# A change to a kernel

A Trainium2 kernel in raw Bass for eight cores. Each change is traced through the code before it is run; then its result is given, and at the end why.

## The inputs

From the reference program:

~~~python
kernel_name = 'mk_seq_postln_d1_jaxref_1024_4cdcf6'
def setup_inputs(seed: int = 0):
    np.random.seed(seed)
    _w = jnp.asarray
    def _L0_attn_setup():
        import jax, jax.numpy as jnp
        import numpy as np
        D_MODEL = 1024
        N_HEADS = 16
        def get_freqs(seq, n_dim):
            inv = 1.0 / 10000.0 ** (jnp.arange(0, n_dim, 2, dtype=jnp.float32) / n_dim)
            pos = jnp.arange(seq, dtype=jnp.float32)
            return pos[:, None] * inv[None, :]
        def rope(x, freq):
            xf = x.astype(jnp.float32)
            x1 = xf[..., 0::2]
            x2 = xf[..., 1::2]
            cos = jnp.cos(freq)[None, :, None, :]
            sin = jnp.sin(freq)[None, :, None, :]
            r1 = x1 * cos - x2 * sin
            r2 = x1 * sin + x2 * cos
            out = jnp.stack([r1, r2], axis=-1).reshape(x.shape)
            return out.astype(x.dtype)
        key = jax.random.key(seed)
        k1, k2, k3, k4, k5 = jax.random.split(key, 5)
        batch, seq = (2, 2048)
        x = jax.random.normal(k1, (batch, seq, D_MODEL), dtype=jnp.float16)
        scale = jnp.float16(0.02)
        qw = jax.random.normal(k2, (D_MODEL, D_MODEL), dtype=jnp.float16) * scale
        kw = jax.random.normal(k3, (D_MODEL, D_MODEL), dtype=jnp.float16) * scale
        vw = jax.random.normal(k4, (D_MODEL, D_MODEL), dtype=jnp.float16) * scale
        ow = jax.random.normal(k5, (D_MODEL, D_MODEL), dtype=jnp.float16) * scale
        return {'x': x, 'qw': qw, 'kw': kw, 'vw': vw, 'ow': ow}
    _L0_attn_in = _L0_attn_setup()
    def _L0_ffn_setup():
        import jax, jax.numpy as jnp
        import numpy as np
        H = 1024
        I = 4096
        E = 4
        LN_EPS = 1e-12
        def _layer_norm(x, gamma, beta, eps=LN_EPS):
            mu = jnp.mean(x, axis=-1, keepdims=True)
            var = jnp.mean(jnp.square(x - mu), axis=-1, keepdims=True)
            return (x - mu) * jax.lax.rsqrt(var + eps) * gamma + beta
        key = jax.random.key(seed)
        ks = jax.random.split(key, 8)
        B, S = (4, 512)
        scale = 0.02
        return {'hidden_states': jax.random.normal(ks[0], (B, S, H), jnp.float32), 'W_router': jax.random.normal(ks[1], (H, E), jnp.float32) * scale, 'W1': jax.random.normal(ks[2], (E, H, I), jnp.float32) * scale, 'b1': jax.random.normal(ks[3], (E, I), jnp.float32) * scale, 'Wo': jax.random.normal(ks[4], (I, H), jnp.float32) * scale, 'bo': jax.random.normal(ks[5], (H,), jnp.float32) * scale, 'ln_gamma': jnp.ones((H,), jnp.float32), 'ln_beta': jnp.zeros((H,), jnp.float32)}
    _L0_ffn_in = _L0_ffn_setup()
    _d = {
        "L0_attn_x": _L0_attn_in["x"],
        "L0_attn_qw": _L0_attn_in["qw"],
        "L0_attn_kw": _L0_attn_in["kw"],
        "L0_attn_vw": _L0_attn_in["vw"],
        "L0_attn_ow": _L0_attn_in["ow"],
        "L0_ffn_W_router": _L0_ffn_in["W_router"],
        "L0_ffn_W1": _L0_ffn_in["W1"],
        "L0_ffn_b1": _L0_ffn_in["b1"],
        "L0_ffn_Wo": _L0_ffn_in["Wo"],
        "L0_ffn_bo": _L0_ffn_in["bo"],
        "L0_ffn_ln_gamma": _L0_ffn_in["ln_gamma"],
        "L0_ffn_ln_beta": _L0_ffn_in["ln_beta"],
    }
    _x0 = _d["L0_attn_x"]
    _d["L0_attn_x"] = jax.random.normal(jax.random.fold_in(jax.random.key(seed), 1), (16, 2048, 1024), dtype=_x0.dtype)
    del _x0
    return _d
~~~

## The kernel

This version passes the check below. Parts that the changes do not touch are left out, as marked.

~~~python
import numpy as np
import concourse.bass as bass
import concourse.mybir as mybir
from concourse.bass_utils import run_bass_kernel_spmd
F32 = mybir.dt.float32
F16 = mybir.dt.float16
I32 = mybir.dt.int32
U8 = mybir.dt.uint8
AF = mybir.ActivationFunctionType
ALU = mybir.AluOpType
AX = mybir.AxisListType
D = 1024
S = 2048
NSEQ = 2
T = NSEQ * S
NT = T // 128
NH = 16
NCH = 8
TG = 512
NTG = S // TG
NP = NH // 2
NGR = NTG * NP
NE = 4
DFF = 4096
NIC = DFF // 128
SCALE = 1.0 / 32.0
MASKVAL = -60000.0
LN_EPS_OUT = 1e-5
LN_EPS_IN = 1e-12
NBIG = 16
NSMALL = 3
NB = NBIG + NSMALL
NST = 2 * NBIG + NSMALL
SLOTS = 128 * NST
CAP = 212832
# ... lines 36 to 39 left out
    def __init__(self, nc, base, lo, hi):
        self.nc, self.base, self.at, self.hi = nc, base, lo, hi
    def alloc(self, name, shape, dtype):
        per_part = int(np.prod(shape[1:])) * mybir.dt.size(dtype)
        h = self.nc.alloc_sbuf_tensor_at(name, list(shape), dtype, offset=self.base + self.at)
        self.at += (per_part + 31) // 32 * 32
        assert self.at <= self.hi, (name, self.at, self.hi)
        return h
def build():
    nc = bass.Bass("TRN2", target_bir_lowering=False)
    xT_d = nc.dram_tensor("xT", [D, T], F16, kind="ExternalInput").ap()
    xrows_d = nc.dram_tensor("xrows", [T, D], F16, kind="ExternalInput").ap()
    qw_d = nc.dram_tensor("qwq", [4, 128, NCH * 256], F16, kind="ExternalInput").ap()
    kw_d = nc.dram_tensor("kwq", [4, 128, NCH * 256], F16, kind="ExternalInput").ap()
    vw_d = nc.dram_tensor("vwh", [2, 128, NCH * 512], F16, kind="ExternalInput").ap()
    ow_d = nc.dram_tensor("oww", [D, D], F16, kind="ExternalInput").ap()
    wrb_d = nc.dram_tensor("wrb", [128, NE * D], F32, kind="ExternalInput").ap()
    w1_d = nc.dram_tensor("w1r", [NIC, 4, 128, 1024], F32, kind="ExternalInput").ap()
    b1_d = nc.dram_tensor("b1c", [128, 128], F32, kind="ExternalInput").ap()
    wo_d = nc.dram_tensor("wor", [NIC, 128, D], F32, kind="ExternalInput").ap()
    bo_d = nc.dram_tensor("bor", [128, D], F32, kind="ExternalInput").ap()
    gam_d = nc.dram_tensor("gamt", [128, D], F32, kind="ExternalInput").ap()
    bet_d = nc.dram_tensor("bett", [128, D], F32, kind="ExternalInput").ap()
    out_d = nc.dram_tensor("out", [T + SLOTS, D], F32, kind="ExternalOutput").ap()
    x1f_d = nc.dram_tensor("x1f", [T, D], F32, kind="Internal").ap()
    sums_d = nc.dram_tensor("sums", [2, 1024], F32, kind="Internal").ap()
    rec_d = nc.dram_tensor("recs", [2, 1024], F32, kind="Internal").ap()
    gd_d = nc.dram_tensor("gd", [NST, 128, NIC, 2, 128], F16, kind="Internal").ap()
# ... lines 68 to 70 left out
    cc_d = nc.inline_tensor(np.tile(np.cos(freq), (4, 1)).astype(np.float32), "cc_c")
    ss_d = nc.inline_tensor(np.tile(np.sin(freq), (4, 1)).astype(np.float32), "ss_c")
# ... lines 73 to 92 left out
    backing = nc.alloc_sbuf_tensor("backing", [128, CAP], U8)
    base = nc.lookup_mloc(backing).addr
    RP = Region(nc, base, 0, FREE0)
# ... lines 96 to 98 left out
    vec_s = RP.alloc("vecs", [128, 32], F32)
    eps5_s = RP.alloc("eps5", [128, 1], F32)
# ... lines 101 to 108 left out
    RA = Region(nc, base, FREE0, E0)
    qT_s = [RA.alloc(f"qT{p}", [128, S], F16) for p in range(NP)]
    kT_s = [RA.alloc(f"kT{p}", [128, S], F16) for p in range(NP)]
    vp_s = RA.alloc("vp", [128, 12 * 1040], F16)
    vf_s = RA.alloc("vf", [128, 4 * 1040], F32)
    RX = Region(nc, base, E0, E1)
    xts_s = RX.alloc("xts", [128, NCH * S], F16)
    rt1_s = RX.alloc("rt1", [128, 2 * TG], F32)
    RX = Region(nc, base, E1, CAP)
    wqk_s = [[RX.alloc(f"w{n}{i}", [128, NCH * 256], F16) for n in "qk"] for i in range(2)]
    wv_s = RX.alloc("wv", [128, NCH * 512], F16)
    ccs_s = RX.alloc("ccs", [128, S], F32)
    sss_s = RX.alloc("sss", [128, S], F32)
    rt2_s = RX.alloc("rt2", [128, 2 * TG], F32)
    ro_s = [RX.alloc(f"ro{n}", [128, 2 * S], F16) for n in "qk"]
    vst_s = [RX.alloc(f"vst{i}", [128, 512], F16) for i in range(2)]
    RE = Region(nc, base, E0, E1)
    e32_s = [RE.alloc(f"e32_{i}", [128, 1024], F32) for i in range(3)]
    ef_s = [RE.alloc(f"ef_{i}", [128, 1024], F32) for i in range(2)]
# ... lines 128 to 130 left out
    RE = Region(nc, base, E1, CAP)
    raw_s = [RE.alloc(f"raw{i}", [65, 1024], F32) for i in range(3)]
    bc_s = RE.alloc("bc", [64, 1024], F32)
    sq16a_s = nc.alloc_sbuf_tensor_at("sq16a", [128, D], F16, offset=base + RE.at)
    t32_s = RE.alloc("t32", [128, TG], F32)
    athi_s = [RE.alloc(f"athi{p}", [128, TG], F16) for p in range(NP)]
    atlo_s = [RE.alloc(f"atlo{p}", [128, TG], F16) for p in range(NP)]
    ow_s = RE.alloc("ow", [128, NP * D], F16)
    xrow_s = [RE.alloc(f"xrow{i}", [128, D], F16) for i in range(2)]
    z_s = [RE.alloc(f"z{i}", [128, D], F32) for i in range(2)]
    RF = Region(nc, base, FREE0, CAP)
# ... lines 142 to 158 left out
    RR = Region(nc, base, XL0, X1)
# ... lines 160 to 185 left out
    RX = Region(nc, base, X0, XL0)
    xr_s = [RX.alloc(f"xr{i}", [128, D], F32) for i in range(4)]
    RW = Region(nc, base, X0, X1)
# ... lines 189 to 198 left out
    PA = nc.alloc_psum_tensor("PA", [128, 2048], F32)
    PB = nc.alloc_psum_tensor("PB", [128, 1024], F32)
    PC = nc.alloc_psum_tensor("PC", [128, 1024], F32)
    def sem(name):
        return nc.alloc_semaphore(name=f"sem_{name}")
    d_const = sem("d_const")
    d_xts, d_cs, d_ow, d_wv = sem("d_xts"), sem("d_cs"), sem("d_ow"), sem("d_wv")
    d_wqk = [sem(f"d_wqk{i}") for i in range(2)]
    d_ro = [sem(f"d_ro{i}") for i in range(2)]
    d_xrow = [sem(f"d_xrow{i}") for i in range(2)]
    d_su, d_sl, d_rs, d_bc = sem("d_su"), sem("d_sl"), sem("d_rs"), sem("d_bc")
    d_x1st = [sem(f"d_x1st{i}") for i in range(2)]
# ... lines 211 to 222 left out
                                          sem("crow_k"))
    sc_t, exp_s, hi_s, lo_p, pv_t = (
        sem("sc_t"), sem("exp_s"), sem("hi_s"), sem("lo_p"), sem("pv_t"))
    raw_k, rc_v, mul_v, atl_v = sem("raw_k"), sem("rc_v"), sem("mul_v"), sem("atl_v")
    ow_t, z_v, ms_s, var_v, rt_s, x1_v = (sem("ow_t"), sem("z_v"), sem("ms_s"), sem("var_v"),
                                          sem("rt_s"), sem("x1_v"))
    lg_v, oh_v, rank_t, bin_v, rh_v, id_t, id_v = (
# ... lines 230 to 240 left out
    def group(s, g):
        return s * NGR + g
    def n_units(g):
        return 4 * (g // NP) + 4
    def unit0(s, g):
        qg, p = g // NP, g % NP
        return s * 320 + NP * 2 * qg * (qg + 1) + p * n_units(g)
    def unit_cols(g, kt):
        return max(0, kt - 4 * (g // NP)) * 128
    def split(n):
        return n % 4 != 3
    def splits(n):
        return n + 1 - (n + 1) // 4
    def split_unit(a):
        return a // 3 * 4 + a % 3
    def v_tile(kt):
        k, v = (splits(kt) - 1, vp_s) if split(kt) else (kt // 4, vf_s)
        return v[:, k * 1040:(k + 1) * 1040]
    def both(t):
        return t[:, :].rearrange("p (h c) -> p h c", h=2)
    TASKS = [(g, k) for g in range(NGR) for k in range(n_units(g))]
    def done_tasks(g, i):
        qg, m = g // NP, g % NP * n_units(g) + i
        return min(320, unit0(0, g) + i + 4 * qg + 8 + m // (8 * (qg + 1)))
    def tasks(g, i):
        return TASKS[done_tasks(g, i):done_tasks(g, i + 1)]
    def ready(g, i, after):
        m = unit0(0, g) + i - after
        if m < 0:
            return []
        gg, k = TASKS[m]
        return [a for a, b in tasks(gg, k) if b == n_units(a) - 1]
    def bursts(g):
        if g == NGR - 1:
            return NTG - 1
        return g // NP - 1 if g % NP == 2 and g > NP else None
    LAG = 3
    def kc(name):
        o, n = KO[name]
        return kc_s[:, o:o + n]
    def bin_tiles(b):
        return [2 * b, 2 * b + 1] if b < NBIG else [NBIG + b]
    def bin_cols(b):
        return (256 * b, 256) if b < NBIG else (256 * NBIG + 128 * (b - NBIG), 128)
    NG = NIC * NB
    def sync_prog(E):
        for dst, srcp in ((attc_s, att_d.ap()), (id32_s, id32_d.ap())):
            E.dma_start(out=dst[:], in_=srcp).then_inc(d_const, 16)
        def xts_load(s):
            E.dma_start(out=xts_s[:].rearrange("p (d t) -> p d t", d=NCH),
                        in_=xT_d[:, s * S:(s + 1) * S].rearrange("(d p) t -> p d t", p=128)
                        ).then_inc(d_xts, 16)
        def wqk_load(s, qd):
            if 4 * s + qd >= 2:
                E.wait_ge(proj_t, 32 * s + 8 * (qd - 1))
            for w, src in enumerate((qw_d, kw_d)):
                E.dma_start(out=wqk_s[qd % 2][w][:], in_=src[qd]).then_inc(d_wqk[qd % 2], 16)
        def rotated_out(s, qd, w):
            n = (s * 4 + qd) * 2 + w
            E.wait_ge(rope_v, 4 * (n + 1))
            for j in range(2):
                dst = (qT_s, kT_s)[w][2 * qd + j]
                for hh in range(2):
                    for eo in range(2):
                        r = 64 * j + 32 * hh
                        E.dma_start(out=dst[64 * hh + 32 * eo:64 * hh + 32 * eo + 32, :],
                                    in_=ro_s[w][r:r + 32, eo * S:(eo + 1) * S]
                                    ).then_inc(d_ro[w], 16)
        def sums_out(s, g):
            G = group(s, g)
            E.wait_ge(raw_k, G + 1)
            E.dma_start(out=sums_d[G % 2:G % 2 + 1, :], in_=raw_s[G % 3][64:65, :]).then_inc(d_su, 16)
            E.wait_ge(d_su, 16 * (G + 1))
            if G >= 2:
                E.wait_ge(rc_v, G - 1)
            E.dma_start(out=sm_in[G % 2][:],
                        in_=sums_d[G % 2:G % 2 + 1, :].rearrange("a (p c) -> (a p) c", c=8)
                        ).then_inc(d_sl, 16)
        def recips_back(s, g):
            G = group(s, g)
            E.wait_ge(rc_v, G + 1)
            E.dma_start(out=rec_d[G % 2:G % 2 + 1, :].rearrange("a (p c) -> (a p) c", c=8),
                        in_=sm_rc[G % 2][:]).then_inc(d_rs, 16)
            E.wait_ge(d_rs, 16 * (G + 1))
            if G:
                E.wait_ge(mul_v, G)
            E.dma_start(out=bc_s[:], in_=rec_d[G % 2:G % 2 + 1, :].broadcast_to([64, 1024])
                        ).then_inc(d_bc, 16)
        def residual_rows(s, k, half):
            for tt in (2 * half, 2 * half + 1):
                t = s * 16 + 4 * k + tt
                if t >= 2:
                    E.wait_ge(z_v, t - 1)
                E.dma_start(out=xrow_s[t % 2][:], in_=xrows_d[t * 128:(t + 1) * 128, :]
                            ).then_inc(d_xrow[t % 2], 16)
        for s in range(NSEQ):
            if s == 0:
                xts_load(0)
            else:
                E.wait_ge(pv_t, 320 * s)
                xts_load(s)
                for i in range(2):
                    E.wait_ge(d_x1st[i], 16 * 8 * s)
                E.wait_ge(ow_t, 16 * s)
            wqk_load(s, 0)
            E.dma_start(out=wv_s[:], in_=vw_d[0]).then_inc(d_wv, 16)
            for dst, srcp in ((ccs_s, cc_d.ap()), (sss_s, ss_d.ap())):
                E.dma_start(out=dst[:], in_=srcp).then_inc(d_cs, 16)
            wqk_load(s, 1)
            for qd in range(4):
                if qd in (1, 2):
# ... lines 352 to 363 left out
            E.dma_start(out=ow_s[:].rearrange("p (d t) -> p d t", d=NP),
                        in_=ow_d.rearrange("(d p) t -> p d t", p=128)).then_inc(d_ow, 16)
            for g in range(NGR):
                sums_out(s, g)
                if g % NP == 1 and g > NP:
                    residual_rows(s, g // NP - 1, 1)
                recips_back(s, g)
                if g % NP == 6:
                    residual_rows(s, g // NP, 0)
                elif g == NGR - 1:
                    residual_rows(s, NTG - 1, 1)
        for i in range(2):
            E.wait_ge(d_x1st[i], 16 * 8 * NSEQ)
        E.wait_ge(ow_t, 16 * NSEQ)
        E.wait_ge(z_v, 16 * NSEQ)
        for dst, srcp in ((wrb_s, wrb_d), (b1_s, b1_d), (kc_s, kc_d.ap()), (tri_s, tri_d.ap())):
            E.dma_start(out=dst[:], in_=srcp).then_inc(d_rc, 16)
        def w1_load(k):
            if k >= 2:
                E.wait_ge(sll_v, 2 * (k - 1))
            E.dma_start(out=stage_s[k % 2][:], in_=w1_d[k // 4, k % 4]).then_inc(d_slab[k % 2], 16)
# ... lines 385 to 420 left out
        for dst, srcp in ((gam_s, gam_d), (bet_s, bet_d)):
# ... lines 422 to 424 left out
    def pool_prog(E):
        def lows(s, g, kt):
            n = unit0(s, g) + kt
            if split(n):
                a = splits(n) - 1
                c0 = unit_cols(g, kt)
                E.wait_ge(exp_s, n + 1)
                E.wait_ge(hi_s, a + 1)
                if a >= 3:
                    E.wait_ge(pv_t, split_unit(a - 3) + 1)
                E.tensor_tensor(both(elo_s[a % 3])[:, :, c0:512], both(e32_s[a % 3])[:, :, c0:512],
                                both(ehi_s[a % 3])[:, :, c0:512], ALU.subtract).then_inc(lo_p, 1)
        for s in range(NSEQ):
            E.wait_ge(vproj_t, 32 * (s + 1))
            E.wait_ge(rope_v, 32 * (s + 1))
            for g in range(NGR):
                for kt in range(n_units(g)):
                    lows(s, g, kt)
                if bursts(g) is not None:
                    for tt in range(4):
                        t = s * 16 + bursts(g) * 4 + tt
                        E.wait_ge(x1_v, t + 1)
                        E.dma_start(out=x1f_d[t * 128:(t + 1) * 128, :],
                                    in_=z_s[t % 2][:]).then_inc(d_x1st[t % 2], 16)
        def row_gather(st):
            E.indirect_dma_start(
                rows_s[st % 2][:], None, x1f_d[:, :],
                IndirectOffsetOnAxis(idg_s[:, st:st + 1], 0)).then_inc(d_rows[st % 2], 16)
        def bin_gather(b):
            for st in bin_tiles(b):
                if st >= 2:
                    E.wait_ge(tr_t, st - 1)
                row_gather(st)
        def g_store(ic, b):
            G = ic * NB + b
            t0, n = bin_tiles(b)[0], len(bin_tiles(b))
            E.wait_ge(gl_v, G + 1)
            E.dma_start(out=gd_d[t0:t0 + n, :, ic].rearrange("t p h c -> p t (h c)"),
                        in_=gst_s[G % 3][:, 0:256 * n].rearrange("p (t x) -> p t x", t=n)
                        ).then_inc(d_gst[G % 3], 16)
# ... lines 465 to 476 left out
        E.dma_start(out=bo_s[:], in_=bo_d).then_inc(d_bo, 16)
# ... lines 478 to 480 left out
        def out_scatter(st):
            E.wait_ge(out_v, st + 1)
            E.indirect_dma_start(
                out_d[:, :], IndirectOffsetOnAxis(ids_s[:, st:st + 1], 0),
                y_s[st % 2][:], None).then_inc(d_out[st % 2], 16)
# ... lines 486 to 503 left out
    def tensor_prog(E):
        E.wait_ge(d_const, 16 * 2)
        def qk_task(s, qd, w, tg):
            u = s * 32 + qd * 8 + w * 4 + tg
            ps = PA[:, (u % 2) * 1024:(u % 2) * 1024 + 1024]
            if w == 0 and tg == 0:
                E.wait_ge(d_wqk[qd % 2], 32 * (2 * s + qd // 2 + 1))
            if u >= 2:
                E.wait_ge(rope_rd, u - 1)
            for dc in range(NCH):
                rhs = xts_s[:, dc * S + tg * TG:dc * S + (tg + 1) * TG]
                for eo in range(2):
                    mm = E.matmul(ps[:, eo * 512:(eo + 1) * 512],
                                  wqk_s[qd % 2][w][:, dc * 256 + eo * 128:dc * 256 + eo * 128 + 128],
                                  rhs, start=(dc == 0), stop=(dc == NCH - 1))
            mm.then_inc(proj_t, 1)
        def v_task(s, half, tt):
            u = s * 32 + half * 16 + tt
            ps = PB[:, (u % 2) * 512:(u % 2) * 512 + 512]
            if tt == 0:
                E.wait_ge(d_wv, 16 * (2 * s + half + 1))
            if u >= 2:
                E.wait_ge(vev_s, u - 1)
            for dc in range(NCH):
                mm = E.matmul(ps, xts_s[:, dc * S + tt * 128:dc * S + (tt + 1) * 128],
                              wv_s[:, dc * 512:(dc + 1) * 512],
                              start=(dc == 0), stop=(dc == NCH - 1))
            mm.then_inc(vproj_t, 1)
        def max_task(s, g, k):
            G, qg, p = group(s, g), g // NP, g % NP
# ... lines 534 to 549 left out
        def shift_rows(s, g):
            G = group(s, g)
            E.wait_ge(negc_v, G + 1)
            if G:
                E.wait_ge(crow_k, 2 * G)
            for h in range(2):
                for j in range(4):
                    mm = E.matmul(PB[96:97, 512 * h + 128 * j:512 * h + 128 * j + 128],
                                  negc_s[:, 4 * h + j:4 * h + j + 1], id16_s,
                                  start=True, stop=True)
            mm.then_inc(crow_t, 1)
# ... lines 561 to 607 left out
        def values_back(s, g, i, first):
            while i < LAG and g > first:
                g, i = g - 1, i + n_units(g - 1)
            if i >= LAG:
                values(s, g, i - LAG)
        def output_part(tt, ps, pairs):
            for c in pairs:
                for lo in range(2):
                    at = (atlo_s if lo else athi_s)[c][:, tt * 128:(tt + 1) * 128]
                    for jg in range(2):
                        mm = E.matmul(ps[:, jg * 512:(jg + 1) * 512], at,
                                      ow_s[:, c * D + jg * 512:c * D + (jg + 1) * 512],
                                      start=(c == 0 and lo == 0), stop=(c == NP - 1 and lo == 1))
            return mm
        def output_rows(s, g, k, first):
            last = unit0(s, g) + n_units(g)
            t = s * 16 + 4 * k
            early = NP if k < NTG - 1 else NP - 3
            E.wait_ge(atl_v, group(s, NP * k) + early)
            E.wait_ge(d_ow, 16 * (s + 1))
            E.wait_ge(mx_v, s * 320 + done_tasks(g, n_units(g)))
            mm = output_part(0, PC, range(early))
            if k < NTG - 1:
                mm.then_inc(ow_t, 1)
            for i in range(n_units(g), n_units(g) + LAG):
                values_back(s, g, i, first)
            E.wait_ge(exp_s, last)
            E.wait_ge(hi_s, splits(last - 1))
            if k < NTG - 1:
# ... lines 637 to 639 left out
                output_part(3, PC, range(NP)).then_inc(ow_t, 1)
                E.wait_ge(z_v, t + 3)
            else:
                output_part(1, PA[:, 0:1024], range(early))
                output_part(2, PA[:, 1024:2048], range(early))
                E.wait_ge(raw_k, group(s, g) + 1)
                output_part(3, PB, range(early))
                E.wait_ge(atl_v, group(s, g) + 1)
                for tt, ps in enumerate((PC[:, :], PA[:, 0:1024], PA[:, 1024:2048], PB[:, :])):
                    output_part(tt, ps, range(early, NP)).then_inc(ow_t, 1)
        for s in range(NSEQ):
            if s > 0:
                E.wait_ge(z_v, 16 * s)
                E.wait_ge(raw_k, NGR * s)
            E.wait_ge(d_xts, 16 * (s + 1))
            for qd in range(4):
                for w in range(2):
                    for tg in range(NTG):
# ... lines 658 to 696 left out
        def bin_transposes(b):
            for st in bin_tiles(b):
                PX = (PB, PC)[st % 2]
                E.wait_ge(d_rows[st % 2], 16 * (st // 2 + 1))
                if st >= 2:
                    E.wait_ge(trl_v, st - 1)
                for c in range(NCH):
                    mm = E.transpose(PX[:, c * 128:(c + 1) * 128],
                                     rows_s[st % 2][:, c * 128:(c + 1) * 128], id32_s[:])
                mm.then_inc(tr_t, 1)
# ... lines 707 to 712 left out
        for ic in range(NIC):
# ... lines 714 to 716 left out
            for b in range(NB):
                G = ic * NB + b
# ... lines 719 to 769 left out
    def scalar_prog(E):
        E.wait_ge(k_eps, 1)
        def exps(s, g, kt):
            n = unit0(s, g) + kt
            c0 = unit_cols(g, kt)
            ps = both(PA[:, (n % 2) * 1024:(n % 2) * 1024 + 1024])[:, :, c0:512]
            E.wait_ge(sc_t, n + 1)
            if split(n):
                a = splits(n) - 1
                if a >= 3:
                    E.wait_ge(lo_p, a - 2)
                E.activation(both(e32_s[a % 3])[:, :, c0:512], ps, AF.Exp,
                             scale=SCALE).then_inc(exp_s, 1)
                if a >= 3:
                    E.wait_ge(pv_t, split_unit(a - 3) + 1)
                E.activation(both(ehi_s[a % 3])[:, :, c0:512], ps, AF.Exp,
                             scale=SCALE).then_inc(hi_s, 1)
            else:
                if n >= 8:
                    E.wait_ge(pv_t, n - 7)
                E.activation(both(ef_s[n // 4 % 2])[:, :, c0:512], ps, AF.Exp,
                             scale=SCALE).then_inc(exp_s, 1)
        def result_out(s, g):
            G = group(s, g)
            E.wait_ge(pv_t, unit0(s, g) + n_units(g))
            if G >= 3:
                E.wait_ge(mul_v, G - 2)
            E.activation(raw_s[G % 3][:], PB[0:65, :], AF.Copy).then_inc(raw_k, 1)
        def shift_out(s, g):
            G = group(s, g)
            E.wait_ge(crow_t, G + 1)
            for h in range(2):
                E.activation(crow_s[G % 3][64 * h:64 * h + 1, :],
                             PB[96:97, 512 * h:512 * h + 512], AF.Copy).then_inc(crow_k, 1)
        for s in range(NSEQ):
            if s > 0:
                E.wait_ge(pv_t, 320 * s)
            for half in range(2):
                for tt in range(16):
# ... lines 809 to 828 left out
            for g in range(NGR):
                nu = n_units(g)
                for i in range(nu):
                    exps(s, g, i)
                    for a in ready(g, i, 3):
                        shift_out(s, a)
                    if i == LAG - 1 and g > first:
                        result_out(s, g - 1)
                if bursts(g) is not None:
                    result_out(s, g)
                    first = g + 1
                    for tt in range(4):
                        t = s * 16 + bursts(g) * 4 + tt
                        E.wait_ge(z_v, t + 1)
                        E.activation(sq16a_s[:], z_s[t % 2][:], AF.Square,
                                     accum_out=vec_s[:, 10:11])
                        E.mul(vec_s[:, 1:2], vec_s[:, 8:9], 1.0 / D)
                        E.drain()
                        E.square(vec_s[:, 2:3], vec_s[:, 1:2]).then_inc(ms_s, 1)
                        E.wait_ge(var_v, t + 1)
                        E.activation(vec_s[:, 4:5], vec_s[:, 3:4], AF.Sqrt,
                                     bias=eps5_s[:]).then_inc(rt_s, 1)
        def w1_high(ic):
            if ic >= 2:
                E.wait_ge(ff_t, (ic - 1) * NB)
            for dc in range(NCH):
                k = ic * 4 + dc // 2
                E.wait_ge(d_slab[k % 2], 16 * (k // 2 + 1))
                E.activation(w1t_s[ic % 2][2 * dc][:],
                             stage_s[k % 2][:, dc % 2 * 512:dc % 2 * 512 + 512],
                             AF.Copy).then_inc(slh_s, 1)
        def high_rows(b):
            for st in bin_tiles(b):
                PX = (PB, PC)[st % 2]
                E.wait_ge(tr_t, st + 1)
                E.activation(xh_all[:, :, st * 128:(st + 1) * 128],
                             PX[:, :].rearrange("p (d c) -> p d c", c=128),
                             AF.Copy).then_inc(trh_s, 1)
# ... lines 867 to 870 left out
        for ic in range(NIC):
            if ic + 1 < NIC and ic:
                w1_high(ic + 1)
            for b in range(NB):
                if ic == 0 and b + 1 < NB:
                    high_rows(b + 1)
                G = ic * NB + b
# ... lines 878 to 916 left out
        def te(t):
            return t[:].rearrange("p (t e) -> p t e", e=NE)
        def per_e(ap):
            return ap.unsqueeze(1).broadcast_to([128, NT, NE])
# ... lines 921 to 938 left out
        E.tensor_tensor(te(ge_s), te(ge_s), per_e(kc("first")), ALU.mult)
# ... lines 940 to 1033 left out
        def edges(lo, hi, first, last, got, wrk):
            n = hi - lo
            num = kc("bins")[:, lo:hi].unsqueeze(2).broadcast_to([128, n, NE])
            E.tensor_tensor(got[:, lo:hi], num, first.unsqueeze(1).broadcast_to([128, n, NE]),
                            ALU.is_ge)
            E.tensor_tensor(wrk[:, lo:hi], num, last.unsqueeze(1).broadcast_to([128, n, NE]),
                            ALU.is_lt)
            E.drain()
            E.tensor_tensor(got[:, lo:hi], got[:, lo:hi], wrk[:, lo:hi], ALU.mult)
            E.drain()
# ... lines 1044 to 1083 left out
    def vector_prog(E):
# ... lines 1085 to 1087 left out
        def rotate(s, qd, w, tg):
            u = s * 32 + qd * 8 + w * 4 + tg
            ps = both(PA[:, (u % 2) * 1024:(u % 2) * 1024 + 1024])
            cols = slice(tg * TG, (tg + 1) * TG)
            E.wait_ge(proj_t, u + 1)
            E.tensor_tensor(both(rt1_s), ps, ccs_s[:, cols].unsqueeze(1).broadcast_to([128, 2, TG]),
                            ALU.mult)
            E.tensor_tensor(both(rt2_s), ps, sss_s[:, cols].unsqueeze(1).broadcast_to([128, 2, TG]),
# ... lines 1096 to 1104 left out
        def max_part(s, g, k):
            qg = g // NP
            j, ch = k // (qg + 1), k % (qg + 1)
            w = 512 if ch < qg else 128 * (j + 1)
            n = unit0(s, g) + k
            E.wait_ge(mx_t, n + 1)
            E.tensor_reduce(mxc_s[g % 2][:].rearrange("p (h j c) -> p h j c", h=2, j=4)[:, :, j, ch],
                            both(PC)[:, :, 0:w], AX.X, ALU.max).then_inc(mx_v, 1)
        def max_all(s, g):
            G = group(s, g)
            E.drain()
            if G:
                E.wait_ge(crow_t, G)
            E.tensor_reduce(negc_s[:].rearrange("p (h j) -> p h j", h=2),
                            mxc_s[g % 2][:].rearrange("p (h j c) -> p h j c", h=2, j=4)[:, :, :, 0:g // NP + 1],
                            AX.X, ALU.max, negate=True).then_inc(negc_v, 1)
            E.drain()
        def reciprocals(s, g):
            G = group(s, g)
            E.wait_ge(d_sl, 16 * (G + 1))
            if G >= 2:
                E.wait_ge(d_rs, 16 * (G - 1))
            E.reciprocal(sm_rc[G % 2][:], sm_in[G % 2][:]).then_inc(rc_v, 1)
        def normalize(s, g, step):
            G, p = group(s, g), g % NP
            raw = raw_s[G % 3]
            if step == 0:
                E.wait_ge(d_bc, 16 * (G + 1))
                E.tensor_tensor(t32_s[0:64, :], raw[0:64, 0:512], bc_s[:, 0:512], ALU.mult)
            elif step == 1:
                E.tensor_tensor(t32_s[64:128, :], raw[0:64, 512:1024], bc_s[:, 512:1024],
                                ALU.mult).then_inc(mul_v, 1)
                E.drain()
            elif step == 2:
                if g >= NP:
                    E.wait_ge(ow_t, s * 16 + 4 * (g // NP))
                E.tensor_copy(athi_s[p][:], t32_s[:])
                E.drain()
            else:
                E.tensor_tensor(atlo_s[p][:], t32_s[:], athi_s[p][:],
                                ALU.subtract).then_inc(atl_v, 1)
                E.drain()
        def residual_norm(s, k):
            for tt in range(4):
                t = s * 16 + k * 4 + tt
                z = z_s[t % 2]
                ps = (PC[:, :], PA[:, 0:1024], PA[:, 1024:2048], PC[:, :] if k < NTG - 1 else PB[:, :])[tt]
                E.wait_ge(ow_t, t + 1)
                E.wait_ge(d_xrow[t % 2], 16 * (t // 2 + 1))
                if t >= 2:
                    E.wait_ge(d_x1st[t % 2], 16 * (t // 2))
                E.scalar_tensor_tensor(z[:], ps, 1.0, xrow_s[t % 2][:], ALU.mult, ALU.add,
                                       accum_out=vec_s[:, 8:9]).then_inc(z_v, 1)
                E.wait_ge(ms_s, t + 1)
                E.scalar_tensor_tensor(vec_s[:, 3:4], vec_s[:, 10:11], 1.0 / D, vec_s[:, 2:3],
                                       ALU.mult, ALU.subtract).then_inc(var_v, 1)
                E.drain()
                E.wait_ge(rt_s, t + 1)
                E.reciprocal(vec_s[:, 5:6], vec_s[:, 4:5])
                E.drain()
                E.tensor_scalar(z[:], z[:], vec_s[:, 1:2], vec_s[:, 5:6], ALU.subtract,
                                ALU.mult).then_inc(x1_v, 1)
        for s in range(NSEQ):
            E.wait_ge(d_cs, 32 * (s + 1))
            for qd in range(4):
                for w in range(2):
                    for tg in range(NTG):
# ... lines 1172 to 1184 left out
            for g in range(NGR):
                nu = n_units(g)
                for i in range(nu):
# ... lines 1188 to 1190 left out
                            max_all(s, a)
                    if i == 0 and g >= 2:
                        reciprocals(s, g - 2)
                    if i < 4 and g >= 3:
                        normalize(s, g - 3, i)
                if g == NGR - 1:
                    for a in (g - 2, g - 1, g):
                        if a > g - 2:
                            reciprocals(s, a)
                        for step in range(4):
                            normalize(s, a, step)
                if bursts(g) is not None:
                    residual_norm(s, bursts(g))
        route(E)
        def w1_low(ic):
            if ic >= 2:
                E.wait_ge(ff_t, (ic - 1) * NB)
            for dc in range(NCH):
                E.wait_ge(slh_s, ic * NCH + dc + 1)
                E.tensor_tensor(w1t_s[ic % 2][2 * dc + 1][:],
                                stage_s[(ic * 4 + dc // 2) % 2][:, dc % 2 * 512:dc % 2 * 512 + 512],
                                w1t_s[ic % 2][2 * dc][:], ALU.subtract).then_inc(sll_v, 1)
        def low_rows(b):
            for st in bin_tiles(b):
                PX = (PB, PC)[st % 2]
                E.wait_ge(trh_s, st + 1)
                E.tensor_tensor(xl_all[:, :, st * 128:(st + 1) * 128],
                                PX[:, :].rearrange("p (d c) -> p d c", c=128),
                                xh_all[:, :, st * 128:(st + 1) * 128],
                                ALU.subtract).then_inc(trl_v, 1)
        w1_low(0)
        low_rows(0)
        for ic in range(NIC):
            if ic + 1 < NIC and ic:
                w1_low(ic + 1)
            for b in range(NB):
                if ic == 0 and b + 1 < NB:
                    low_rows(b + 1)
                G = ic * NB + b
# ... lines 1230 to 1272 left out
        def _(eng):
            sync_prog(eng)
        @block.gpsimd
        def _(eng):
            pool_prog(eng)
        @block.tensor
        def _(eng):
            tensor_prog(eng)
        @block.scalar
        def _(eng):
            scalar_prog(eng)
        @block.vector
        def _(eng):
            vector_prog(eng)
# ... lines 1287 to 1301 left out
    for qd in range(4):
# ... lines 1303 to 1308 left out
    def by_columns(w, n):
        return np.ascontiguousarray(
            w.reshape(NCH, 128, D // n, n).transpose(2, 1, 0, 3).reshape(D // n, 128, NCH * n))
# ... lines 1312 to 1336 left out
def kernel(**inputs):
    in_maps = _stage_inputs(inputs)
    nc = build()
    res = run_bass_kernel_spmd(nc, in_maps, core_ids=list(range(8)))
    out = np.concatenate([np.asarray(r["out"])[:T] for r in res.results], axis=0)
    return out.reshape(16, 2048, 1024).astype(np.float32)
~~~

## The check

Each version is built for the chip and then run in the instruction-level simulator with its race detector on. The run must end, and the outputs must be finite and agree with the reference within bounds. A version can fail by a data race, a semaphore race, a deadlock, NaN or inf, wrong values, a read of memory that it has not written, or a refusal by the build. The simulator fills memory that was never written with NaN and refuses most reads of bytes that still belong to an earlier tile.

## Change 1, to the kernel above

~~~diff
--- before.py
+++ after.py
@@ -112,16 +112,18 @@
     vp_s = RA.alloc("vp", [128, 12 * 1040], F16)
     vf_s = RA.alloc("vf", [128, 4 * 1040], F32)
     RX = Region(nc, base, E0, E1)
-    xts_s = RX.alloc("xts", [128, NCH * S], F16)
+    xts_s = [RX.alloc("xts0", [128, NCH * TG], F16)]
+    wqk_s = [[RX.alloc(f"w{n}0", [128, NCH * 256], F16) for n in "qk"]]
+    wv_s = RX.alloc("wv", [128, NCH * 512], F16)
     rt1_s = RX.alloc("rt1", [128, 2 * TG], F32)
+    rt2_s = RX.alloc("rt2", [128, 2 * TG], F32)
+    vst_s = [RX.alloc(f"vst{i}", [128, 512], F16) for i in range(2)]
     RX = Region(nc, base, E1, CAP)
-    wqk_s = [[RX.alloc(f"w{n}{i}", [128, NCH * 256], F16) for n in "qk"] for i in range(2)]
-    wv_s = RX.alloc("wv", [128, NCH * 512], F16)
+    xts_s += [RX.alloc(f"xts{i}", [128, NCH * TG], F16) for i in range(1, NTG)]
+    wqk_s += [[RX.alloc(f"w{n}1", [128, NCH * 256], F16) for n in "qk"]]
     ccs_s = RX.alloc("ccs", [128, S], F32)
     sss_s = RX.alloc("sss", [128, S], F32)
-    rt2_s = RX.alloc("rt2", [128, 2 * TG], F32)
     ro_s = [RX.alloc(f"ro{n}", [128, 2 * S], F16) for n in "qk"]
-    vst_s = [RX.alloc(f"vst{i}", [128, 512], F16) for i in range(2)]
     RE = Region(nc, base, E0, E1)
     e32_s = [RE.alloc(f"e32_{i}", [128, 1024], F32) for i in range(3)]
     ef_s = [RE.alloc(f"ef_{i}", [128, 1024], F32) for i in range(2)]
@@ -202,7 +204,9 @@
     def sem(name):
         return nc.alloc_semaphore(name=f"sem_{name}")
     d_const = sem("d_const")
-    d_xts, d_cs, d_ow, d_wv = sem("d_xts"), sem("d_cs"), sem("d_ow"), sem("d_wv")
+    d_xts = [sem(f"d_xts{i}") for i in range(NTG)]
+    d_cs = [sem(f"d_cs{i}") for i in range(NTG)]
+    d_ow, d_wv = sem("d_ow"), sem("d_wv")
     d_wqk = [sem(f"d_wqk{i}") for i in range(2)]
     d_ro = [sem(f"d_ro{i}") for i in range(2)]
     d_xrow = [sem(f"d_xrow{i}") for i in range(2)]
@@ -223,7 +227,8 @@
                                           sem("crow_k"))
     sc_t, exp_s, hi_s, lo_p, pv_t = (
         sem("sc_t"), sem("exp_s"), sem("hi_s"), sem("lo_p"), sem("pv_t"))
-    raw_k, rc_v, mul_v, atl_v = sem("raw_k"), sem("rc_v"), sem("mul_v"), sem("atl_v")
+    raw_k, rc_v, mul_p, ath_p, atl_p = (sem("raw_k"), sem("rc_v"), sem("mul_p"), sem("ath_p"),
+                                        sem("atl_p"))
     ow_t, z_v, ms_s, var_v, rt_s, x1_v = (sem("ow_t"), sem("z_v"), sem("ms_s"), sem("var_v"),
                                           sem("rt_s"), sem("x1_v"))
     lg_v, oh_v, rank_t, bin_v, rh_v, id_t, id_v = (
@@ -286,15 +291,31 @@
     def sync_prog(E):
         for dst, srcp in ((attc_s, att_d.ap()), (id32_s, id32_d.ap())):
             E.dma_start(out=dst[:], in_=srcp).then_inc(d_const, 16)
-        def xts_load(s):
-            E.dma_start(out=xts_s[:].rearrange("p (d t) -> p d t", d=NCH),
-                        in_=xT_d[:, s * S:(s + 1) * S].rearrange("(d p) t -> p d t", p=128)
-                        ).then_inc(d_xts, 16)
+        def xts_load(s, tg):
+            c = s * S + tg * TG
+            E.dma_start(out=xts_s[tg][:].rearrange("p (d t) -> p d t", d=NCH),
+                        in_=xT_d[:, c:c + TG].rearrange("(d p) t -> p d t", p=128)
+                        ).then_inc(d_xts[tg], 16)
+        def angles(tg):
+            for dst, srcp in ((ccs_s, cc_d.ap()), (sss_s, ss_d.ap())):
+                E.dma_start(out=dst[:, tg * TG:(tg + 1) * TG],
+                            in_=srcp[:, tg * TG:(tg + 1) * TG]).then_inc(d_cs[tg], 16)
         def wqk_load(s, qd):
             if 4 * s + qd >= 2:
                 E.wait_ge(proj_t, 32 * s + 8 * (qd - 1))
             for w, src in enumerate((qw_d, kw_d)):
                 E.dma_start(out=wqk_s[qd % 2][w][:], in_=src[qd]).then_inc(d_wqk[qd % 2], 16)
+        def first_loads(s):
+            if s:
+                E.wait_ge(pv_t, 320 * s)
+            wqk_load(s, 0)
+            xts_load(s, 0)
+            E.dma_start(out=wv_s[:], in_=vw_d[0]).then_inc(d_wv, 16)
+        def x1_out(s, k):
+            for t in range(s * 16 + 4 * k, s * 16 + 4 * k + 4):
+                E.wait_ge(x1_v, t + 1)
+                E.dma_start(out=x1f_d[t * 128:(t + 1) * 128, :],
+                            in_=z_s[t % 2][:]).then_inc(d_x1st[t % 2], 16)
         def rotated_out(s, qd, w):
             n = (s * 4 + qd) * 2 + w
             E.wait_ge(rope_v, 4 * (n + 1))
@@ -323,7 +344,7 @@
                         in_=sm_rc[G % 2][:]).then_inc(d_rs, 16)
             E.wait_ge(d_rs, 16 * (G + 1))
             if G:
-                E.wait_ge(mul_v, G)
+                E.wait_ge(mul_p, G)
             E.dma_start(out=bc_s[:], in_=rec_d[G % 2:G % 2 + 1, :].broadcast_to([64, 1024])
                         ).then_inc(d_bc, 16)
         def residual_rows(s, k, half):
@@ -335,17 +356,15 @@
                             ).then_inc(d_xrow[t % 2], 16)
         for s in range(NSEQ):
             if s == 0:
-                xts_load(0)
+                first_loads(0)
             else:
-                E.wait_ge(pv_t, 320 * s)
-                xts_load(s)
                 for i in range(2):
                     E.wait_ge(d_x1st[i], 16 * 8 * s)
                 E.wait_ge(ow_t, 16 * s)
-            wqk_load(s, 0)
-            E.dma_start(out=wv_s[:], in_=vw_d[0]).then_inc(d_wv, 16)
-            for dst, srcp in ((ccs_s, cc_d.ap()), (sss_s, ss_d.ap())):
-                E.dma_start(out=dst[:], in_=srcp).then_inc(d_cs, 16)
+            for tg in range(NTG):
+                if tg:
+                    xts_load(s, tg)
+                angles(tg)
             wqk_load(s, 1)
             for qd in range(4):
                 if qd in (1, 2):
@@ -367,11 +386,15 @@
                 sums_out(s, g)
                 if g % NP == 1 and g > NP:
                     residual_rows(s, g // NP - 1, 1)
+                    x1_out(s, g // NP - 1)
                 recips_back(s, g)
                 if g % NP == 6:
                     residual_rows(s, g // NP, 0)
                 elif g == NGR - 1:
+                    if s + 1 < NSEQ:
+                        first_loads(s + 1)
                     residual_rows(s, NTG - 1, 1)
+                    x1_out(s, NTG - 1)
         for i in range(2):
             E.wait_ge(d_x1st[i], 16 * 8 * NSEQ)
         E.wait_ge(ow_t, 16 * NSEQ)
@@ -434,18 +457,39 @@
                     E.wait_ge(pv_t, split_unit(a - 3) + 1)
                 E.tensor_tensor(both(elo_s[a % 3])[:, :, c0:512], both(e32_s[a % 3])[:, :, c0:512],
                                 both(ehi_s[a % 3])[:, :, c0:512], ALU.subtract).then_inc(lo_p, 1)
+        def normalize(s, g, step):
+            G, p = group(s, g), g % NP
+            raw = raw_s[G % 3]
+            if step == 0:
+                E.wait_ge(d_bc, 16 * (G + 1))
+                if G:
+                    E.wait_ge(atl_p, G)
+                E.tensor_tensor(t32_s[0:64, :], raw[0:64, 0:512], bc_s[:, 0:512], ALU.mult)
+            elif step == 1:
+                E.drain()
+                E.tensor_tensor(t32_s[64:128, :], raw[0:64, 512:1024], bc_s[:, 512:1024],
+                                ALU.mult).then_inc(mul_p, 1)
+                E.wait_ge(mul_p, G + 1)
+            elif step == 2:
+                if g >= NP:
+                    E.wait_ge(ow_t, s * 16 + 4 * (g // NP))
+                E.tensor_copy(athi_s[p][:], t32_s[:]).then_inc(ath_p, 1)
+            else:
+                E.wait_ge(ath_p, G + 1)
+                E.tensor_tensor(atlo_s[p][:], t32_s[:], athi_s[p][:],
+                                ALU.subtract).then_inc(atl_p, 1)
         for s in range(NSEQ):
             E.wait_ge(vproj_t, 32 * (s + 1))
             E.wait_ge(rope_v, 32 * (s + 1))
             for g in range(NGR):
                 for kt in range(n_units(g)):
                     lows(s, g, kt)
-                if bursts(g) is not None:
-                    for tt in range(4):
-                        t = s * 16 + bursts(g) * 4 + tt
-                        E.wait_ge(x1_v, t + 1)
-                        E.dma_start(out=x1f_d[t * 128:(t + 1) * 128, :],
-                                    in_=z_s[t % 2][:]).then_inc(d_x1st[t % 2], 16)
+                    if kt < 4 and g >= 3:
+                        normalize(s, g - 3, kt)
+                if g == NGR - 1:
+                    for a in (g - 2, g - 1, g):
+                        for step in range(4):
+                            normalize(s, a, step)
         def row_gather(st):
             E.indirect_dma_start(
                 rows_s[st % 2][:], None, x1f_d[:, :],
@@ -508,10 +552,12 @@
             ps = PA[:, (u % 2) * 1024:(u % 2) * 1024 + 1024]
             if w == 0 and tg == 0:
                 E.wait_ge(d_wqk[qd % 2], 32 * (2 * s + qd // 2 + 1))
+            if qd == 0 and w == 0:
+                E.wait_ge(d_xts[tg], 16 * (s + 1))
             if u >= 2:
                 E.wait_ge(rope_rd, u - 1)
             for dc in range(NCH):
-                rhs = xts_s[:, dc * S + tg * TG:dc * S + (tg + 1) * TG]
+                rhs = xts_s[tg][:, dc * TG:(dc + 1) * TG]
                 for eo in range(2):
                     mm = E.matmul(ps[:, eo * 512:(eo + 1) * 512],
                                   wqk_s[qd % 2][w][:, dc * 256 + eo * 128:dc * 256 + eo * 128 + 128],
@@ -525,7 +571,8 @@
             if u >= 2:
                 E.wait_ge(vev_s, u - 1)
             for dc in range(NCH):
-                mm = E.matmul(ps, xts_s[:, dc * S + tt * 128:dc * S + (tt + 1) * 128],
+                c = dc * TG + tt % 4 * 128
+                mm = E.matmul(ps, xts_s[tt // 4][:, c:c + 128],
                               wv_s[:, dc * 512:(dc + 1) * 512],
                               start=(dc == 0), stop=(dc == NCH - 1))
             mm.then_inc(vproj_t, 1)
@@ -623,7 +670,7 @@
             last = unit0(s, g) + n_units(g)
             t = s * 16 + 4 * k
             early = NP if k < NTG - 1 else NP - 3
-            E.wait_ge(atl_v, group(s, NP * k) + early)
+            E.wait_ge(atl_p, group(s, NP * k) + early)
             E.wait_ge(d_ow, 16 * (s + 1))
             E.wait_ge(mx_v, s * 320 + done_tasks(g, n_units(g)))
             mm = output_part(0, PC, range(early))
@@ -644,14 +691,13 @@
                 output_part(2, PA[:, 1024:2048], range(early))
                 E.wait_ge(raw_k, group(s, g) + 1)
                 output_part(3, PB, range(early))
-                E.wait_ge(atl_v, group(s, g) + 1)
+                E.wait_ge(atl_p, group(s, g) + 1)
                 for tt, ps in enumerate((PC[:, :], PA[:, 0:1024], PA[:, 1024:2048], PB[:, :])):
                     output_part(tt, ps, range(early, NP)).then_inc(ow_t, 1)
         for s in range(NSEQ):
             if s > 0:
                 E.wait_ge(z_v, 16 * s)
                 E.wait_ge(raw_k, NGR * s)
-            E.wait_ge(d_xts, 16 * (s + 1))
             for qd in range(4):
                 for w in range(2):
                     for tg in range(NTG):
@@ -793,7 +839,7 @@
             G = group(s, g)
             E.wait_ge(pv_t, unit0(s, g) + n_units(g))
             if G >= 3:
-                E.wait_ge(mul_v, G - 2)
+                E.wait_ge(mul_p, G - 2)
             E.activation(raw_s[G % 3][:], PB[0:65, :], AF.Copy).then_inc(raw_k, 1)
         def shift_out(s, g):
             G = group(s, g)
@@ -801,6 +847,15 @@
             for h in range(2):
                 E.activation(crow_s[G % 3][64 * h:64 * h + 1, :],
                              PB[96:97, 512 * h:512 * h + 512], AF.Copy).then_inc(crow_k, 1)
+        def layer_norm(s, k, tt):
+            t = s * 16 + k * 4 + tt
+            E.wait_ge(z_v, t + 1)
+            E.activation(sq16a_s[:], z_s[t % 2][:], AF.Square, accum_out=vec_s[:, 10:11])
+            E.mul(vec_s[:, 1:2], vec_s[:, 8:9], 1.0 / D)
+            E.drain()
+            E.square(vec_s[:, 2:3], vec_s[:, 1:2]).then_inc(ms_s, 1)
+            E.wait_ge(var_v, t + 1)
+            E.activation(vec_s[:, 4:5], vec_s[:, 3:4], AF.Sqrt, bias=eps5_s[:]).then_inc(rt_s, 1)
         for s in range(NSEQ):
             if s > 0:
                 E.wait_ge(pv_t, 320 * s)
@@ -830,6 +885,8 @@
                 nu = n_units(g)
                 for i in range(nu):
                     exps(s, g, i)
+                    if g == first and g and i == 0:
+                        layer_norm(s, bursts(g - 1), 3)
                     for a in ready(g, i, 3):
                         shift_out(s, a)
                     if i == LAG - 1 and g > first:
@@ -837,17 +894,8 @@
                 if bursts(g) is not None:
                     result_out(s, g)
                     first = g + 1
-                    for tt in range(4):
-                        t = s * 16 + bursts(g) * 4 + tt
-                        E.wait_ge(z_v, t + 1)
-                        E.activation(sq16a_s[:], z_s[t % 2][:], AF.Square,
-                                     accum_out=vec_s[:, 10:11])
-                        E.mul(vec_s[:, 1:2], vec_s[:, 8:9], 1.0 / D)
-                        E.drain()
-                        E.square(vec_s[:, 2:3], vec_s[:, 1:2]).then_inc(ms_s, 1)
-                        E.wait_ge(var_v, t + 1)
-                        E.activation(vec_s[:, 4:5], vec_s[:, 3:4], AF.Sqrt,
-                                     bias=eps5_s[:]).then_inc(rt_s, 1)
+                    for tt in range(3 if g < NGR - 1 else 4):
+                        layer_norm(s, bursts(g), tt)
         def w1_high(ic):
             if ic >= 2:
                 E.wait_ge(ff_t, (ic - 1) * NB)
@@ -1089,6 +1137,8 @@
             u = s * 32 + qd * 8 + w * 4 + tg
             ps = both(PA[:, (u % 2) * 1024:(u % 2) * 1024 + 1024])
             cols = slice(tg * TG, (tg + 1) * TG)
+            if qd == 0 and w == 0:
+                E.wait_ge(d_cs[tg], 32 * (s + 1))
             E.wait_ge(proj_t, u + 1)
             E.tensor_tensor(both(rt1_s), ps, ccs_s[:, cols].unsqueeze(1).broadcast_to([128, 2, TG]),
                             ALU.mult)
@@ -1125,25 +1175,6 @@
             if G >= 2:
                 E.wait_ge(d_rs, 16 * (G - 1))
             E.reciprocal(sm_rc[G % 2][:], sm_in[G % 2][:]).then_inc(rc_v, 1)
-        def normalize(s, g, step):
-            G, p = group(s, g), g % NP
-            raw = raw_s[G % 3]
-            if step == 0:
-                E.wait_ge(d_bc, 16 * (G + 1))
-                E.tensor_tensor(t32_s[0:64, :], raw[0:64, 0:512], bc_s[:, 0:512], ALU.mult)
-            elif step == 1:
-                E.tensor_tensor(t32_s[64:128, :], raw[0:64, 512:1024], bc_s[:, 512:1024],
-                                ALU.mult).then_inc(mul_v, 1)
-                E.drain()
-            elif step == 2:
-                if g >= NP:
-                    E.wait_ge(ow_t, s * 16 + 4 * (g // NP))
-                E.tensor_copy(athi_s[p][:], t32_s[:])
-                E.drain()
-            else:
-                E.tensor_tensor(atlo_s[p][:], t32_s[:], athi_s[p][:],
-                                ALU.subtract).then_inc(atl_v, 1)
-                E.drain()
         def residual_norm(s, k):
             for tt in range(4):
                 t = s * 16 + k * 4 + tt
@@ -1165,7 +1196,6 @@
                 E.tensor_scalar(z[:], z[:], vec_s[:, 1:2], vec_s[:, 5:6], ALU.subtract,
                                 ALU.mult).then_inc(x1_v, 1)
         for s in range(NSEQ):
-            E.wait_ge(d_cs, 32 * (s + 1))
             for qd in range(4):
                 for w in range(2):
                     for tg in range(NTG):
@@ -1191,14 +1221,9 @@
                             max_all(s, a)
                     if i == 0 and g >= 2:
                         reciprocals(s, g - 2)
-                    if i < 4 and g >= 3:
-                        normalize(s, g - 3, i)
                 if g == NGR - 1:
-                    for a in (g - 2, g - 1, g):
-                        if a > g - 2:
-                            reciprocals(s, a)
-                        for step in range(4):
-                            normalize(s, a, step)
+                    reciprocals(s, g - 1)
+                    reciprocals(s, g)
                 if bursts(g) is not None:
                     residual_norm(s, bursts(g))
         route(E)
~~~

### Trace

1. Inventory of the diff, in order.
- Layout: `xts_s` becomes four 8192 B tiles. `xts0`, `wqk[0]`, `wv`, `rt1`, `rt2` and `vst` sit at E0; `xts1..3`, `wqk[1]`, `ccs`, `sss` and `ro` sit at E1.
- Semaphores: `d_xts` and `d_cs` become lists; `mul_v` and `atl_v` become `mul_p`, `ath_p` and `atl_p`.
- Sync: `xts_load(s, tg)`, `angles`, `first_loads` and `x1_out` are new. The next sequence's first loads move before its loop, and the x1f stores move from Pool to sync.
- Pool: `normalize` moves here from the vector engine and the stores leave.
- Tensor: per-tg `d_xts` waits, new `xts_s` indexing, `atl_p` waits.
- Scalar: `layer_norm` is factored out, and its fourth row moves behind `exps(s, g+1, 0)`.
- Vector: per-tg `d_cs` waits; `normalize` removed, `reciprocals` kept.

2. Space. E0 now holds 8192 + 8192 + 8192 + 4096 + 4096 + 2048 = 34816 B against 36864 B before, so it fits. E1 holds 24576 + 8192 + 16384 + 16384 = 65536 B against 63488 B. The growth is 2048 B, and FREE0, E0 and E1 are set in left-out lines, so the total cannot be formed.

3. Projection indexing. Trip dc=7, tg=3 reads `xts_s[3][:, 3584:4096]`. In `v_task`, tt=13 reads tile 3 at dc*512 + 128. Both match the `(d t)` layout with t=512. `qk_task` waits `d_xts[tg]` at 16*(s+1) for qd=0, w=0, and the four tg trips cover all tiles before later tasks read them. `d_cs[tg]` takes two increments of 16 per sequence and is waited at 32*(s+1). Counts agree.

4. Does the early `first_loads(1)` overwrite live bytes? It waits `pv_t` 320, the last value matmul of sequence 0. That matmul follows every `exps` and every `lows`, so e32, ef and the other tiles that those steps fill are no longer in use. `wqk_load(1, 0)` also waits `proj_t` 24, the last use of slot 0. The E1 tiles are loaded only after `d_x1st` reaches 128 on both semaphores and `ow_t` reaches 16. By then `athi`, `atlo` and `raw` have been consumed.

5. E0 at the start of attention. `rt1` and `rt2` now lie inside the first 32768 B, near the tiles allocated in the left-out lines after `ef_s`. Pool begins with `E.wait_ge(rope_v, 32 * (s + 1))`, which covers its writes. Scalar's early writes depend on left-out waits, so nothing is concluded there.

6. `normalize` on Pool, internally. Step 0 writes `t32_s[0:64]`; step 1 drains and then writes `t32_s[64:128]`, incrementing `mul_p`, and waits for it. Step 2 increments `ath_p`; step 3 waits `ath_p` G+1 and increments `atl_p`; the next step 0 waits `atl_p` G. The Trainium skill's GPSIMD page warns that consecutive Pool instructions do not order the eight cores against each other; the drain and these waits cover each pair. All operands are SBUF, so Pool may use them. `raw` reuse waits `mul_p` G-2 and `bc` reuse waits `mul_p` G.

7. Who else touches the bytes of `t32_s`? The allocation reads `sq16a_s = nc.alloc_sbuf_tensor_at("sq16a", [128, D], F16, offset=base + RE.at)` followed directly by `t32_s = RE.alloc("t32", [128, TG], F32)`. Both are 2048 B per partition at the same offset: a full alias. `sq16a_s` is written by scalar's Square in `layer_norm`. In the old code, vector ran both `normalize` and `residual_norm`. Its queue reached the next `normalize` only after waiting `ms_s` and `rt_s` for all four rows, so the alias was ordered. `normalize` now runs on Pool, and those waits stayed on vector.

8. Run the first burst, s=0, g=10, k=0. Pool runs `normalize(7)` during g=10, kt 0..3, reaching `atl_p` 8. `output_rows` waits `atl_p` 8 before its matmuls, so rows t=0..2 square into the alias only after normalize(7). Is the fourth row equally ordered against `normalize(8)`?
- Scalar's order: `layer_norm` for tt=0, 1, 2, then `exps(0, 11, 0)`, then `layer_norm(0, 0, 3)`, then `exps(0, 11, 1)`.
- unit0(0, 11) = 32 + 3*8 = 56, which is split, so `lows(0, 11, 0)` waits `exp_s` 57 and a `hi_s` count, both met by `exps(0, 11, 0)`, ahead of the fourth row.
- Pool's next instruction is `normalize(0, 8, 0)`: wait `d_bc` 16*9, wait `atl_p` 8, write `t32_s[0:64]`.

9. Test those waits for a hidden order. `d_bc` 144 comes from `recips_back(0, 8)`, which needs `rc_v` 9 and `mul_p` 8. `rc_v` 9 comes from `reciprocals(0, 8)` at vector's g=10, i=0, before `residual_norm`; `mul_p` 8 comes from normalize(7). Neither depends on the fourth row. Tensor's last wait in the visible part of `output_rows`, `E.wait_ge(z_v, t + 3)`, covers only three z rows. The fourth Square waits `z_v` 4, which vector produces and Pool never waits for. In the other direction, nothing in `layer_norm` waits for Pool's step 0: the `z_v` 4 chain goes through `ow_t` 4 and the xrow load, not through `normalize(8)`.

10. The two writes are therefore unordered: scalar's Square over `sq16a_s`, partitions 0..127, and Pool's multiply into `t32_s[0:64]`. Step 1 needs `exps(11, 1)`, which scalar's strict FIFO places behind the Square, so only step 0 is exposed. If the Square lands last, step 2 copies squared residuals into `athi_s[0]`. The same window recurs at g=18 and g=26. At g=31 all normalizes finish before the last `ow_t` increments, so no window opens there.

11. Remaining places, briefly. `x1_out` on sync runs after `residual_rows(..., 1)`. The loads for t=2 and t=3 wait `z_v` 1 and 2, which need no store, while z for t=2 waits `d_x1st[0]` 16 from store t=0. Can that close a cycle? The row loads wait only for `z_v` t-1. For t=3 this is `z_v` 2, the second row, which needs no store of this burst, so sync proceeds to its stores. No cycle forms.

12. Weighing. Loads, counts and Pool's internal waits hold, apart from the left-out waits of step 5. The fault met first is the t32/sq16a alias once `normalize` left vector's queue while the fourth `layer_norm` slid behind `exps(g+1, 0)`. It lacks an ordering edge on every schedule, so the race detector should report it in the first sequence, ahead of any comparison of values. The forecast is a data race.

Verdict before the run: it fails with a data race (chance of passing: 8 in 100).

### Result

The version failed with a data race.

~~~text
RaceCondition: Single-core race (core 0)
WRITE(t32_112) without proper synchronization with prior op WRITE(sq16a_111) which is Activation instruction #188, but this WRITE is only synchronized with Activation instructions through #187.
Prior Instruction I-64017 : ACT Activation out=[dt.float16@sq16a_111_set:[[1024, 128], [1, 1024]], dt.float32@vecs_45_set+10:[[32, 128], [1, 1]]] in=[dt.float32@z1_133_set:[[1024, 128], [1, 1024]], 0, 1, 0] func=ActivationFunctionType.Square 
Current Instruction I-2113 :  PL TensorTensor out=[dt.float32@t32_112_set:[[512, 64], [1, 512]]] in=[dt.float32@raw2_109_set:[[1024, 64], [1, 512]], dt.float32@bc_110_set:[[1024, 64], [1, 512]]] op=AluOpType.mult 
~~~

## Trying a fix

Steps 7 to 10 found it: #188 is the Square of row t=3 (`z1`) into `sq16a_111`, and I-2113 is Pool's step 0 of `normalize(0, 8, 0)` (`raw2`, 64 partitions) into `t32_112`. Pool must wait for the burst's fourth `ms_s` increment; separating the tiles needs unprinted space.

~~~diff
--- before.py
+++ after.py
@@ -465,4 +465,6 @@
                 if G:
                     E.wait_ge(atl_p, G)
+                if g >= NP:
+                    E.wait_ge(ms_s, s * 16 + 4 * (g // NP))
                 E.tensor_tensor(t32_s[0:64, :], raw[0:64, 0:512], bc_s[:, 0:512], ALU.mult)
             elif step == 1:
~~~

`ms_s` rises after the Square and a drain, so 4, 8 and 12 per sequence order all four Squares before groups 8, 16 and 24. Earlier uses are ordered by `atl_p` through `ow_t` and `z_v`. The new wait could deadlock, but the fourth row needs only tensor, vector, sync and `exps(g+1, 0)`, whose Pool inputs are already done. Left-out waits or a second hidden race remain the risk; passing is likely. Chance of passing: 83 in 100.

The patched version passed the check.

The run confirms that the added wait closes the race at all three middle bursts in both sequences and closes no cycle of waits; the patched version was not run on a chip. It cures the fault by order. It gives up the overlap of step 0 with the burst's fourth row. Separate tiles are the other place to mend. The try was wrong that they need unprinted space: the build accepted change 1's projection tiles, 65536 B from E1 under `assert self.at <= self.hi`, while the attention tiles from `raw_s` to `z_s` take 63488 B from the same E1. The 2048 B between them are what `sq16a_s` needs.

## Why change 1 failed

The deciding rule is that two engines' writes to the same bytes need an order between them. It comes from the message and from the Trainium skill's overview, which describes the engines as independent processors that only semaphores synchronize. Before the change, vector ran both `normalize` and `residual_norm`, so its waits on `ms_s` and `rt_s` for each row came before its next write of `t32_s`. A chip could be harmed (not run): a Square that lands after step 0 overwrites partitions 0 to 63 before step 2 copies them.

The trace in hindsight. Steps 7 to 9 decided it: equal offsets and sizes, a split unit, and no wait linking the fourth Square to Pool's step 0. Step 2 left the space total open; the failing version already reached the simulator, so its layout had been accepted by the build. Step 5 rested on left-out waits; the patched version passes with the same layout, so the simulator finds no race over `rt1` and `rt2`. The recurrence at g=18 and g=26 follows from the code but was never reported by itself, since the failing run stopped at its first report and the patch orders those bursts as well.

To carry over. When work moves from one engine to another, look for tiles that share its bytes, through a hand-given offset or a reused region, and check that where the old engine's queue and waits ordered their uses, some wait still orders them on the new one.
